# Shorter opening of the macaron kernel: a separate first layernorm on the vector engine, reordered first loads and weight splits, and a later wait for the low half in the three-pass matmuls

A Trainium2 kernel in raw Bass, reviewed for correctness before it was run.

## The reference

~~~python
import numpy as np
import jax
import jax.numpy as jnp
def _softmax(x, axis=-1):
    return jax.nn.softmax(x, axis=axis)
def _gelu(x):
    return jax.nn.gelu(x, approximate=True)
def _silu(x):
    return jax.nn.silu(x)
def _sigmoid(x):
    return jax.nn.sigmoid(x)
def _layernorm(x, axis=-1, eps=1e-05):
    m = jnp.mean(x, axis=axis, keepdims=True)
    v = jnp.var(x, axis=axis, keepdims=True)
    return (x - m) / jnp.sqrt(v + eps)
def _scatter_add(tgt, idx, src, axis=0):
    return tgt.at[idx].add(src)
def _segment_sum(src, seg, n):
    return jax.ops.segment_sum(src, seg, n)
kernel_name = 'mk_macaron_d1_jaxref_r8_19b785'
def setup_inputs(seed: int=0):
    np.random.seed(seed)
    _w = jnp.asarray
    def _L0_attn_setup():
        import jax, jax.numpy as jnp
        from jax import lax
        import numpy as np
        D_MODEL, D_INNER, D_STATE, D_CONV, DT_RANK = (128, 256, 16, 4, 64)
        B, L = (2, 128)
        key = jax.random.key(seed)
        ks = jax.random.split(key, 10)
        s = lambda *sh: 1.0 / np.sqrt(sh[0])
        return {'x': jax.random.normal(ks[0], (B, L, D_MODEL), jnp.float32), 'W_in': jax.random.normal(ks[1], (D_MODEL, 2 * D_INNER), jnp.float32) * s(D_MODEL), 'conv_w': jax.random.normal(ks[2], (D_INNER, D_CONV), jnp.float32) * s(D_CONV), 'conv_b': jax.random.normal(ks[3], (D_INNER,), jnp.float32) * 0.1, 'W_x': jax.random.normal(ks[4], (D_INNER, DT_RANK + 2 * D_STATE), jnp.float32) * s(D_INNER), 'W_dt': jax.random.normal(ks[5], (DT_RANK, D_INNER), jnp.float32) * s(DT_RANK), 'b_dt': jax.random.uniform(ks[6], (D_INNER,), jnp.float32, -4.0, -2.0), 'A_log': jnp.log(jnp.broadcast_to(jnp.arange(1, D_STATE + 1, dtype=jnp.float32), (D_INNER, D_STATE))), 'D_param': jnp.ones((D_INNER,), jnp.float32), 'W_out': jax.random.normal(ks[7], (D_INNER, D_MODEL), jnp.float32) * s(D_INNER)}
    _L0_attn_in = _L0_attn_setup()
    def _L0_ffn_setup():
        import jax, jax.numpy as jnp
        import numpy as np
        B, S, H = (2, 128, 128)
        E, F = (8, 512)
        GATE_TEMP = 0.1
        key = jax.random.key(seed)
        ks = jax.random.split(key, 6)
        s_h = 1.0 / np.sqrt(H)
        s_f = 1.0 / np.sqrt(F)
        return {'hidden_states': jax.random.normal(ks[0], (B, S, H), dtype=jnp.float32), 'w_router': jax.random.normal(ks[1], (H, E), dtype=jnp.float32) * s_h, 'w_gating': jax.random.normal(ks[2], (H, E), dtype=jnp.float32) * s_h, 'w_gate': jax.random.normal(ks[3], (E, H, F), dtype=jnp.float32) * s_h, 'w_up': jax.random.normal(ks[4], (E, H, F), dtype=jnp.float32) * s_h, 'w_down': jax.random.normal(ks[5], (E, F, H), dtype=jnp.float32) * s_f}
    _L0_ffn_in = _L0_ffn_setup()
    _d = {'L0_attn_x': _L0_attn_in['x'], 'L0_attn_W_in': _L0_attn_in['W_in'], 'L0_attn_conv_w': _L0_attn_in['conv_w'], 'L0_attn_conv_b': _L0_attn_in['conv_b'], 'L0_attn_W_x': _L0_attn_in['W_x'], 'L0_attn_W_dt': _L0_attn_in['W_dt'], 'L0_attn_b_dt': _L0_attn_in['b_dt'], 'L0_attn_A_log': _L0_attn_in['A_log'], 'L0_attn_D_param': _L0_attn_in['D_param'], 'L0_attn_W_out': _L0_attn_in['W_out'], 'L0_ffn_w_router': _L0_ffn_in['w_router'], 'L0_ffn_w_gating': _L0_ffn_in['w_gating'], 'L0_ffn_w_gate': _L0_ffn_in['w_gate'], 'L0_ffn_w_up': _L0_ffn_in['w_up'], 'L0_ffn_w_down': _L0_ffn_in['w_down']}
    _x0 = _d['L0_attn_x']
    _d['L0_attn_x'] = jax.random.normal(jax.random.fold_in(jax.random.key(seed), 1), (4, 1024, 128), dtype=_x0.dtype)
    del _x0
    return _d
def reference(L0_attn_x, L0_attn_W_in, L0_attn_conv_w, L0_attn_conv_b, L0_attn_W_x, L0_attn_W_dt, L0_attn_b_dt, L0_attn_A_log, L0_attn_D_param, L0_attn_W_out, L0_ffn_w_router, L0_ffn_w_gating, L0_ffn_w_gate, L0_ffn_w_up, L0_ffn_w_down):
    def _L0_attn_ref(x, W_in, conv_w, conv_b, W_x, W_dt, b_dt, A_log, D_param, W_out):
        import jax, jax.numpy as jnp
        from jax import lax
        import numpy as np
        D_MODEL, D_INNER, D_STATE, D_CONV, DT_RANK = (128, 256, 16, 4, 64)
        B, L = (2, 128)
        b, l, _ = x.shape
        d_inner, d_conv = conv_w.shape
        dt_rank = W_dt.shape[0]
        d_state = A_log.shape[1]
        xz = x @ W_in
        xs, z = jnp.split(xz, 2, axis=-1)
        xp = jnp.pad(xs, ((0, 0), (d_conv - 1, 0), (0, 0))).transpose(0, 2, 1)
        xc = lax.conv_general_dilated(xp, conv_w[:, None, :], (1,), 'VALID', feature_group_count=d_inner, dimension_numbers=('NCH', 'OIH', 'NCH'))
        xc = jax.nn.silu(xc.transpose(0, 2, 1) + conv_b)
        dbl = xc @ W_x
        dt = jax.nn.softplus(dbl[..., :dt_rank] @ W_dt + b_dt)
        Bm = dbl[..., dt_rank:dt_rank + d_state]
        Cm = dbl[..., dt_rank + d_state:]
        A = -jnp.exp(A_log)
        dA = jnp.exp(dt[..., None] * A)
        dBx = (dt * xc)[..., None] * Bm[:, :, None, :]
        def step(h, inp):
            dA_t, dBx_t, C_t = inp
            h = dA_t * h + dBx_t
            y = jnp.einsum('bdn,bn->bd', h, C_t)
            return (h, y)
        h0 = jnp.zeros((b, d_inner, d_state), x.dtype)
        _, ys = lax.scan(step, h0, (dA.transpose(1, 0, 2, 3), dBx.transpose(1, 0, 2, 3), Cm.transpose(1, 0, 2)))
        y = ys.transpose(1, 0, 2) + xc * D_param
        y = y * jax.nn.silu(z)
        return y @ W_out
    def _L0_ffn_ref(hidden_states, w_router, w_gating, w_gate, w_up, w_down):
        import jax, jax.numpy as jnp
        import numpy as np
        B, S, H = (2, 128, 128)
        E, F = (8, 512)
        GATE_TEMP = 0.1
        x = hidden_states
        router_probs = jax.nn.softmax(jnp.einsum('bsh,he->bse', x, w_router), axis=-1)
        gate_weights = jax.nn.softmax(jnp.einsum('bsh,he->bse', x, w_gating) / GATE_TEMP, axis=-1)
        g = jnp.einsum('bsh,ehf->ebsf', x, w_gate)
        u = jnp.einsum('bsh,ehf->ebsf', x, w_up)
        h = jax.nn.silu(g) * u
        expert_out = jnp.einsum('ebsf,efh->ebsh', h, w_down)
        cw = router_probs * gate_weights
        cw = cw / (jnp.sum(cw, axis=-1, keepdims=True) + 1e-09)
        out = jnp.einsum('ebsh,bse->bsh', expert_out, cw)
        return out
    x = L0_attn_x
    x = x + 0.5 * _L0_ffn_ref(_layernorm(x, axis=-1), L0_ffn_w_router, L0_ffn_w_gating, L0_ffn_w_gate, L0_ffn_w_up, L0_ffn_w_down)
    x = x + _L0_attn_ref(_layernorm(x, axis=-1), L0_attn_W_in, L0_attn_conv_w, L0_attn_conv_b, L0_attn_W_x, L0_attn_W_dt, L0_attn_b_dt, L0_attn_A_log, L0_attn_D_param, L0_attn_W_out)
    x = x + 0.5 * _L0_ffn_ref(_layernorm(x, axis=-1), L0_ffn_w_router, L0_ffn_w_gating, L0_ffn_w_gate, L0_ffn_w_up, L0_ffn_w_down)
    return x
_drawn_inputs = setup_inputs
def setup_inputs(seed=0):
    import zlib
    import numpy as np
    out = dict(_drawn_inputs(seed))
    spreads = {'L0_attn_D_param': (1.0, 0.2)}
    factors = {}
    for name, (base, spread) in spreads.items():
        noise = np.random.default_rng([zlib.crc32(name.encode()), seed]).standard_normal(out[name].shape)
        drawn = base * np.exp(spread * noise) if base else spread * noise
        out[name] = jnp.asarray(drawn.astype(out[name].dtype))
    for name, factor in factors.items():
        out[name] = (out[name] * factor).astype(out[name].dtype)
    return out
~~~

## The kernel before

This version passed the check below.

Parts that the change does not touch are left out, as marked.

~~~python
from contextlib import ExitStack
import numpy as np
import concourse.bass as bass
from concourse import mybir
ALU = mybir.AluOpType
ACT = mybir.ActivationFunctionType
AX = mybir.AxisListType
F32 = mybir.dt.float32
F32R = mybir.dt.float32r
P = 128
T = 512
NT = 8
SUB = T // P
E = 8
FC = 4
SLOTS = E * FC
NS = 16
RT = 64
LAG = 2
AHEAD = 2
NH = LAG + AHEAD + 1
XR = 5
NA = 3
NG = AHEAD + 1
NB = 4 - NG
HR = 4
BR = 3
EPS_LN = 1e-5
EPS_CW = 1e-9
ORDER = [(0, 0), (0, 1), (0, 2), (0, 3), (1, 0), (0, 4), (1, 1), (0, 5), (1, 2), (0, 6), (1, 3), (0, 7), (1, 4), (1, 5), (1, 6), (1, 7)]
NPOS = len(ORDER)
ENDS = (0, NPOS - 1)
POSITION = {kt: p for p, kt in enumerate(ORDER)}
PREP = 8
LATER = 20
LOADR = 7
LATE = 26
LEAD = 2.0
LAST = 2
CALM = 0.9
LATEST = 0.2
SIGNAL = {"pe": .14, "v": .12, "a": .15, "p": .1}
BURST = 2
def timetable():
# ... lines 45 to 47 left out
    def step(*what, after=0.0, **work):
# ... lines 49 to 52 left out
        return after
    def give(b, sem, value, at):
        free.append((at, b, (sem, value)))
        free.sort(key=lambda f: f[0])
    def until(at):
        while clock["pe"] < at:
            yield False
# ... lines 60 to 74 left out
        xn["lock"] = True
    def norm(b, what):
        while ln["lock"]:
            yield False
        ln["lock"] = True
        q = norms[0]
        norms[0] += 1
        yield from rows_of_x()
        yield from calm()
        at = step("ln_sum", q, b, xn["by"], what, after=clock["pe"], a=1.6)
        yield True
        yield from calm()
        at = step("ln_square", q, b, after=at, a=1.6, p=2.0)
        yield from until(at + .3)
        at = step("ln_x", q, b, after=at, a=1.5)
        ln["lock"] = False
        yield from until(at + 0.7)
        bk = yield from take()
        at = step("ln_t", q, bk, pe=.6)
        xn.update(by=("m_tr", q + 1), lock=False)
        return q, bk[0], at
    def prep(p):
        kind, t = ORDER[p]
        q, b, at = yield from norm(t % XR, ("x", t) if kind == 0 else ("x2", t))
# ... lines 99 to 282 left out
    turn, passed = [0], [0]
    def side(but=None):
        mamba_streams()
        for k in ("tail", "prep", "closing"):
# ... lines 287 to 293 left out
    def fill(at):
        while clock["v"] + 1.0 < at:
            mamba_streams()
            if advance("scans") is not True and advance("before") is not True:
                break
    def finish(k, there=lambda: False):
        while k in streams and not there():
            advance(k)
            if k in streams and not there():
                side(k)
                clock["pe"] += .3
    opening = prep(0)
    while not steps or steps[-1][0] != "ln_square":
        next(opening)
        clock["pe"] += .2
    step("w_split", 0, a=1.3, v=1.4)
    while next(opening) != "inputs":
        clock["pe"] += .2
    sil_at, h_at = {}, {}
    for i in range(AHEAD):
        at = step("first_g", i, pe=.69)
        sil_at[i] = step("silu", i, after=at, a=.52)
    run(opening)
    total = NPOS * SLOTS
    nd = 0
    for i in range(total):
        p, r = divmod(i, SLOTS)
        if i + AHEAD < total:
# ... lines 322 to 331 left out
            nd += 1
            if nd % SLOTS == 0:
                streams["tail"] = tail(nd // SLOTS - 1)
            elif nd % FC == 0:
                if nd % SLOTS == FC:
                    finish("prep")
                weigh(nd // FC - 1)
        if p == 0:
            if r % 4 == 0 and r // 4 + 1 < E:
                step("w_split", r // 4 + 1, a=1.3, v=1.4)
                if r // 4 + 4 < E:
                    step("w_load", r // 4 + 4)
            if r == 6:
                step("small_load")
            if r % 2 and 25 <= r <= 29:
                step("set", (r - 25) // 2, v=1.4)
        if r == LOADR and p + 1 < NPOS and ORDER[p + 1][0] == 0 and ORDER[p + 1][1] >= XR:
            step("x_load", ORDER[p + 1][1])
        if p + 1 < NPOS and r >= (PREP if p != 1 else LATER) and p + 1 not in prepared:
# ... lines 351 to 365 left out
class Waits:
    def __init__(self, engine):
        self.engine, self.passed = engine, {}
    def wait_ge(self, sem, value):
        if self.passed.get(id(sem), 0) < value:
            self.passed[id(sem)] = value
            self.engine.wait_ge(sem, value)
def macaron_program(nc, x, W_in, conv_w, conv_b, W_x, W_dt, b_dt, A_log, D_param, W_out,
                    w_router, w_gating, w_gate, w_up, w_down, const, out):
# ... lines 375 to 377 left out
    with ExitStack() as ctx:
        def sb(name, shape, dt=F32):
            return ctx.enter_context(nc.sbuf_tensor(name, shape, dt))
        WG = sb("WG", [P, 2, E, T], F32R)
        WU = sb("WU", [P, 2, E, T], F32R)
        WD = sb("WD", [P, E, FC, P])
        WI = sb("WI", [P, 2, T], F32R)
        WX = sb("WX", [P, 2, 96])
        WT = sb("WT", [P, 2, 256], F32R)
        WO = sb("WO", [P, 2, P])
        WR = sb("WR", [P, 16])
        CON = sb("CON", [P, P])
# ... lines 390 to 394 left out
        XT = sb("XT", [P, XR, SUB, P])
        XN = sb("XN", [P, SUB, P])
        XF = sb("XF", [P, T])
        XH = sb("XH", [P, 2, 2, T], F32R)
        YE = sb("YE", [P, 2, SUB, P])
        HB = sb("HB", [P, NH, T])
        nm = sb("nm", [P, SUB])
        sums = sb("sums", [P, SUB])
        squares = sb("squares", [P, SUB])
        mean = sb("mean", [P, SUB])
        rs = sb("rs", [P, SUB])
        ve = sb("ve", [P, SUB])
        mhalf = sb("mhalf", [P, SUB])
        lg = sb("lg", [P, SUB, 3, E])
        mx = sb("mx", [P, SUB, 2])
        zz = sb("zz", [P, SUB, 3])
        CW = sb("CW", [P, 2, SUB, E])
        sm = sb("sm", [P, SUB])
        BCD = nc.dram_tensor("BCD", [2, 2, NS, T], F32).ap()
        RM = sb("RM", [P, 3, T], F32R)
        DTI = RM[:, 2, :]
        BC = XN[:, :, :].rearrange("p j d -> p (j d)")
        BCB = sb("BCB", [P, BR, 2, T])
        XS = sb("XS", [P, 2, 2, T + 4])
        HT = sb("HT", [P, 2, 3])
        SZ = sb("SZ", [P, 2, 2, T])
        Y = sb("Y", [P, 2, 2, T])
        DX = sb("DX", [P, 2, 2, T + 1])
        DA = sb("DA", [P, NA, 2, T + 1])
        HS = sb("HS", [P, HR, 2, T + 8])
        car = sb("car", [P, 2, NS])
        PS = ctx.enter_context(nc.psum_tensor("PS", [P, 8, T], F32))
        ident = CON[:, 0:P]
        S = {}
        for n in ("c_small c_con c_acc c_y0 c_y1 c_bcd o_x init w_hi w_lo dv "
                  "m_g m_u m_dn m_tr m_lg m_win m_wx m_wt m_wo "
                  "a_sil a_sum a_mean a_sq a_xn a_car a_xf a_xh a_exp a_neg a_rmh a_win a_tap a_yc a_dbl a_abs a_relu a_sexp a_soft a_yd a_da "
                  "v_h v_sub v_norm v_cw v_ye v_mset v_rm v_halo v_cv v_bc v_db v_sc v_hc v_yz v_x2 v_dt v_dx v_y v_xl "
                  "p_ve p_rs p_nm").split():
            S[n] = ctx.enter_context(nc.semaphore(n))
        for b in range(BR):
            S[f"c_bc{b}"] = ctx.enter_context(nc.semaphore(f"c_bc{b}"))
        for t in range(NT):
            S[f"c_x{t}"] = ctx.enter_context(nc.semaphore(f"c_x{t}"))
        for e in range(E):
            for k in "gud":
                S[f"c_w{k}{e}"] = ctx.enter_context(nc.semaphore(f"c_w{k}{e}"))
        NCON, NSMALL = 3, 13
        def f32(ap):
            return ap.bitcast(F32)
        def bank(b):
            return PS[:, NG + 4 + b, :]
        stI = DA[:, 0, 0, 0:T]
        stT = DA[:, 0, 1, 192:448]
        def stage(e, k):
            return (HS[:, 0, k, 0:T], HS[:, 1, k, 0:T], HS[:, 2, k, 0:T], DX[:, 1, k, 0:T])[e % 4]
        def gate(i):
            return PS[:, i % NG, :]
        def up(i):
            return PS[:, NG + i % 2, :]
        def expert(g):
# ... lines 456 to 458 left out
        def wait_position(eng, p):
            if p in ENDS:
                eng.wait_ge(S["v_ye"], (p + 1) * E)
            else:
                eng.wait_ge(S["c_acc"], 16 * added(p, E))
        def carried(m):
            t, n = divmod(m, NS)
            return t // 2 * NS + n + 1
        def wait_count(eng, at):
            if at is not None:
                eng.wait_ge(S[at[0]], at[1])
        def wait_x(eng, what):
            kind, t = what
            if kind == "x":
# ... lines 473 to 475 left out
            else:
                eng.wait_ge(S["v_x2"], t + 1)
        block = ctx.enter_context(nc.Block())
        @block.sync
        def _(sy):
            wt = Waits(sy)
            def w_load(e):
                if e >= 4:
                    wt.wait_ge(S["w_lo"], 2 * (e - 4) + 1)
                sy.dma_start(stage(e, 0), w_gate[e]).then_inc(S[f"c_wg{e}"], 16)
                if e >= 4:
                    wt.wait_ge(S["w_lo"], 2 * (e - 4) + 2)
                sy.dma_start(stage(e, 1), w_up[e]).then_inc(S[f"c_wu{e}"], 16)
                sy.dma_start(WD[:, e, :, :], w_down[e].rearrange("(c p) n -> p c n", p=P)).then_inc(S[f"c_wd{e}"], 16)
            sy.dma_start(XT[:, 0, :, :], xf[0]).then_inc(S["c_x0"], 16)
            sy.dma_start(CON[:, :], const).then_inc(S["c_con"], 16)
            sy.dma_start(WR[:, 0:E], w_router).then_inc(S["c_con"], 16)
            sy.dma_start(WR[:, E:2 * E], w_gating).then_inc(S["c_con"], 16)
            for e in range(4):
                w_load(e)
                sy.dma_start(XT[:, e + 1, :, :], xf[e + 1]).then_inc(S[f"c_x{e + 1}"], 16)
            nout = 0
            for s in steps:
                if s[0] == "w_load":
                    w_load(s[1])
                elif s[0] == "small_load":
                    for dst, src in ((stI, W_in), (WX[:, :, :], W_x.rearrange("(k p) n -> p k n", p=P)),
                                     (stT[0:RT, :], W_dt), (stT[RT:2 * RT, :], W_dt),
                                     (WO[:, :, :], W_out.rearrange("(k p) n -> p k n", p=P)),
                                     (cw_t[:, :, :], conv_w.rearrange("(k p) n -> p k n", p=P)),
                                     (aneg[:, :, :], A_log.rearrange("(k p) n -> p k n", p=P))):
                        sy.dma_start(dst, src).then_inc(S["c_small"], 16)
                    for dst, v in ((cb_t, conv_b), (bdt_t, b_dt), (d_t, D_param)):
                        for k in range(2):
                            sy.dma_start(dst[:, k:k + 1], v.rearrange("(k p o) -> k p o", p=P, o=1)[k]).then_inc(S["c_small"], 16)
                elif s[0] == "bc_store":
                    t = s[1]
                    if t >= 2:
                        wt.wait_ge(S["v_hc"], (t - 1) * NS)
                    wt.wait_ge(S["a_dbl"], 2 * t + 2)
                    sy.dma_start(BCD[t % 2].rearrange("k n l -> (k n) l"), BC[RT:96, :]).then_inc(S["c_bcd"], 16)
                elif s[0] == "bc_load":
                    m = s[1]
                    t, n = divmod(m, NS)
                    wt.wait_ge(S["c_bcd"], 16 * (t + 1))
                    if m >= BR:
                        wt.wait_ge(S["v_hc"], m - BR + 1)
                    sy.dma_start(BCB[:, m % BR, :, :], BCD[t % 2, :, n:n + 1, :].rearrange("k n l -> n k l").broadcast_to([P, 2, T])
                                 ).then_inc(S[f"c_bc{m % BR}"], 16)
                elif s[0] == "x_load":
                    t = s[1]
                    if t >= XR:
                        wt.wait_ge(S["o_x"], 16 * (t - XR + 1))
                    sy.dma_start(XT[:, t % XR, :, :], xf[t]).then_inc(S[f"c_x{t}"], 16)
                elif s[0] == "out":
                    t = s[1]
                    wait_position(wt, POSITION[1, t])
                    if nout:
                        wt.wait_ge(S["o_x"], 16 * nout)
                    sy.dma_start(of[t], XT[:, t % XR, :, :]).then_inc(S["o_x"], 16)
                    nout += 1
            wt.wait_ge(S["o_x"], 16 * nout)
        @block.tensor
        def _(pe):
            wt = Waits(pe)
            def three(o, w, m, sem, first=True, last=True):
                pe.matmul(o, w[0], m[0], start=first, stop=False)
                pe.matmul(o, w[0], m[1], start=False, stop=False)
                z = pe.matmul(o, w[1], m[0], start=False, stop=last)
                if sem:
                    z.then_inc(S[sem], 1)
            for s in steps:
                k = s[0]
                if k == "ln_t":
                    _, q, (b, at) = s
                    wait_count(wt, at)
                    wt.wait_ge(S["a_xn"], q + 1)
                    wt.wait_ge(S["c_con"], 16 * NCON)
                    for j in range(SUB):
                        z = pe.transpose(bank(b)[:, j * P:(j + 1) * P], XN[:, j, :], ident)
                    z.then_inc(S["m_tr"], 1)
                elif k == "p_logits":
                    _, p, (b, at) = s
                    wait_count(wt, at)
                    wt.wait_ge(S["a_xf"], p + 1)
                    for j in range(SUB):
                        z = pe.matmul(bank(b)[:, j * 16:j * 16 + 16], XF[:, j * P:(j + 1) * P], WR[:, :],
                                      start=True, stop=True)
                    z.then_inc(S["m_lg"], 1)
                elif k == "first_g":
                    i = s[1]
                    p, r = divmod(i, SLOTS)
                    e, c = divmod(r, FC)
                    wt.wait_ge(S["w_lo"], 2 * e + 1)
                    wt.wait_ge(S["a_xh"], p + 1)
                    wt.wait_ge(S["v_xl"], p + 1)
                    if i >= NG:
                        wt.wait_ge(S["a_sil"], i - NG + 1)
                    cols = slice(c * P, (c + 1) * P)
                    three(gate(i), (WG[:, 0, e, cols], WG[:, 1, e, cols]), (XH[:, p % 2, 0, :], XH[:, p % 2, 1, :]), "m_g")
                elif k == "first":
                    i = s[1]
                    p, r = divmod(i, SLOTS)
                    e, c = divmod(r, FC)
                    wt.wait_ge(S["w_lo"], 2 * e + 2)
                    wt.wait_ge(S["a_xh"], p + 1)
                    wt.wait_ge(S["v_xl"], p + 1)
                    if i >= 2:
                        wt.wait_ge(S["v_h"], i - 1)
                    cols = slice(c * P, (c + 1) * P)
                    three(up(i), (WU[:, 0, e, cols], WU[:, 1, e, cols]), (XH[:, p % 2, 0, :], XH[:, p % 2, 1, :]), "m_u")
                elif k == "down":
                    i = s[1]
                    p, r = divmod(i, SLOTS)
                    e, c = divmod(r, FC)
                    g = p * E + e
                    if c == 0 and g >= 2:
                        wt.wait_ge(S["v_ye"], g - 1)
                    wt.wait_ge(S[f"c_wd{e}"], 16)
                    wt.wait_ge(S["v_h"], i + 1)
                    for j in range(SUB):
                        z = pe.matmul(expert(g)[:, j, :], HB[:, i % NH, j * P:(j + 1) * P], WD[:, e, c, :],
                                      start=c == 0 and j == 0, stop=c == FC - 1 and j == SUB - 1)
                    z.then_inc(S["m_dn"], 1)
                elif k == "b_in":
                    _, t, j, (b, at) = s
                    wait_count(wt, at)
                    wt.wait_ge(S["a_rmh"], t + 1)
                    wt.wait_ge(S["v_rm"], t + 1)
                    wt.wait_ge(S["v_mset"], 1)
                    cols = slice(j * P, (j + 1) * P)
                    three(bank(b), (WI[:, 0, cols], WI[:, 1, cols]), (RM[:, 0, :], RM[:, 1, :]), "m_win")
                elif k == "b_x":
                    _, t, (b, at), by = s
                    wait_count(wt, at)
                    wt.wait_ge(S["a_yc"], 2 * t + 2)
                    for j in range(2):
                        z = pe.matmul(bank(b)[0:96, :], WX[:, j, :], Y[:, t % 2, j, :], start=j == 0, stop=j == 1)
                    z.then_inc(S["m_wx"], 1)
                elif k == "b_dt":
                    _, t, j, (b, at) = s
                    wait_count(wt, at)
                    wt.wait_ge(S["a_dbl"], 2 * t + 1)
                    wt.wait_ge(S["v_bc"], t + 1)
                    pe.matmul(bank(b), WT[:, 0, j * P:(j + 1) * P], DTI, start=True, stop=False)
                    pe.matmul(bank(b), WT[:, 1, j * P:(j + 1) * P], DTI, start=False, stop=True).then_inc(S["m_wt"], 1)
                elif k == "s_out":
                    _, t, (b, at) = s
                    wait_count(wt, at)
                    wt.wait_ge(S["v_yz"], t + 1)
                    for j in range(SUB):
                        for c in range(2):
# ... lines 628 to 631 left out
        def _(v):
            wt = Waits(v)
            v.memset(mhalf[:, :], -0.5).then_inc(S["init"], 1)
            v.memset(DA[:, :, :, T], 1.0).then_inc(S["init"], 1)
            v.memset(DX[:, :, :, T], 0.0).then_inc(S["init"], 1)
            dv = 0
            def own(z):
                nonlocal dv
                z.then_inc(S["dv"], 1)
                dv += 1
            for s in steps:
                k = s[0]
                if k == "p_max":
                    _, p, b = s
                    l4 = bank(b)[:, 0:SUB * 16].rearrange("p (j g e) -> p j g e", j=SUB, g=2)
                    wt.wait_ge(S["m_lg"], p + 1)
                    own(v.tensor_reduce(mx[:, :, :], l4, AX.X, ALU.max))
                    wt.wait_ge(S["dv"], dv)
                    v.tensor_tensor(lg[:, :, 0:2, :], l4, mx[:, :, :].unsqueeze(3).broadcast_to([P, SUB, 2, E]),
                                    ALU.subtract).then_inc(S["v_sub"], 1)
                elif k == "p_norm":
                    p = s[1]
                    wt.wait_ge(S["a_exp"], p + 1)
                    own(v.tensor_tensor(lg[:, :, 2, :], lg[:, :, 0, :], lg[:, :, 1, :], ALU.mult))
                    wt.wait_ge(S["dv"], dv)
                    own(v.tensor_reduce(zz[:, :, :], lg[:, :, :, :], AX.X, ALU.add))
                elif k == "p_sum":
                    wt.wait_ge(S["dv"], dv)
                    own(v.scalar_tensor_tensor(out=sm[:, :], in0=zz[:, :, 0], scalar=EPS_CW, in1=zz[:, :, 1], op0=ALU.mult,
                                               op1=ALU.mult))
                    wt.wait_ge(S["dv"], dv)
                    own(v.tensor_tensor(sm[:, :], sm[:, :], zz[:, :, 2], ALU.add))
                elif k == "p_cw":
                    p = s[1]
                    wt.wait_ge(S["dv"], dv)
                    own(v.reciprocal(sm[:, :], sm[:, :]))
                    wt.wait_ge(S["dv"], dv)
                    v.scalar_tensor_tensor(out=CW[:, p % 2, :, :], in0=lg[:, :, 2, :], scalar=0.5,
                                               in1=sm[:, :].unsqueeze(2).broadcast_to([P, SUB, E]), op0=ALU.mult, op1=ALU.mult).then_inc(S["v_cw"], 1)
                elif k == "acc":
                    g = s[1]
                    p, e = divmod(g, E)
                    wt.wait_ge(S["m_dn"], FC * (g + 1))
                    wt.wait_ge(S["v_cw"], p + 1)
                    if e == E - 1 and p in ENDS:
                        wt.wait_ge(S["c_acc"], 16 * added(p, E - 1))
                        for j in range(SUB):
                            X = XT[:, ORDER[p][1] % XR, j, :]
                            z = v.scalar_tensor_tensor(out=X, in0=expert(g)[:, j, :], scalar=CW[:, p % 2, j, e:e + 1], in1=X,
                                                       op0=ALU.mult, op1=ALU.add)
                        z.then_inc(S["v_ye"], 1)
                    else:
                        n = added(p, e)
                        if n >= 2:
                            wt.wait_ge(S["c_acc"], 16 * (n - 1))
                        v.tensor_tensor(YE[:, n % 2, :, :], expert(g), CW[:, p % 2, :, e].unsqueeze(2).broadcast_to([P, SUB, P]),
                                        ALU.mult).then_inc(S["v_ye"], 1)
                elif k == "first":
                    i = s[1]
                    H = HB[:, i % NH, :]
                    wt.wait_ge(S["a_sil"], i + 1)
                    wt.wait_ge(S["m_u"], i + 1)
                    v.tensor_tensor(H, up(i), H, ALU.mult).then_inc(S["v_h"], 1)
                elif k == "w_split":
                    e = s[1]
                    for kk, W in enumerate((WG, WU)):
                        wt.wait_ge(S["w_hi"], 2 * e + kk + 1)
                        wt.wait_ge(S[f"c_w{'gu'[kk]}{e}"], 16)
                        v.tensor_tensor(W[:, 1, e, :], stage(e, kk), f32(W[:, 0, e, :]), ALU.subtract).then_inc(S["w_lo"], 1)
                elif k == "set":
                    kk = s[1]
                    wt.wait_ge(S["c_small"], 16 * NSMALL)
                    if kk < 2:
                        hi, lo, src = ((WI[:, 0, :], WI[:, 1, :], stI), (WT[:, 0, :], WT[:, 1, :], stT))[kk]
                        own(v.tensor_copy(hi, src))
                        wt.wait_ge(S["dv"], dv)
                        v.tensor_tensor(lo, src, f32(hi), ALU.subtract)
                    else:
                        wt.wait_ge(S["a_neg"], 1)
                        v.tensor_scalar(aneg[:, :, :], aneg[:, :, :], -1.0, None, ALU.mult).then_inc(S["v_mset"], 1)
                elif k == "b_xl":
                    _, t, q, b = s
                    xs = XS[:, t % 2, :, :]
                    wt.wait_ge(S["a_rmh"], t + 1)
                    wt.wait_ge(S["m_tr"], q + 1)
                    v.tensor_tensor(RM[:, 1, :], bank(b), f32(RM[:, 0, :]), ALU.subtract).then_inc(S["v_rm"], 1)
                    if t >= 2:
                        wt.wait_ge(S["a_da"], (t - 1) * NS)
                    if t % 2 == 0:
                        v.memset(xs[:, :, 0:3], 0.0).then_inc(S["v_halo"], 1)
                    else:
                        wt.wait_ge(S["v_halo"], 2 * t)
                        v.tensor_copy(xs[:, :, 0:3], HT[:, :, :]).then_inc(S["v_halo"], 1)
                elif k == "b_halo":
                    t = s[1]
                    wt.wait_ge(S["a_win"], 4 * t + 2)
                    wt.wait_ge(S["v_halo"], 2 * t + 1)
                    v.tensor_copy(HT[:, :, :], XS[:, t % 2, :, T:T + 3]).then_inc(S["v_halo"], 1)
                elif k == "b_conv":
                    _, t, q, j = s
# ... lines 732 to 771 left out
                elif k == "s_scan":
# ... lines 773 to 779 left out
                    H = HS[:, m % HR, j, 0:w]
                    v.tensor_tensor_scan(H, DA[:, m % NA, j, 0:w], H, car[:, j, n:n + 1] if t % 2 else 0.0,
                                         ALU.mult, ALU.add).then_inc(S["v_sc"], 1)
                elif k == "s_hc":
                    _, t, n = s
                    m = t * NS + n
                    H = HS[:, m % HR, :, 0:T]
                    wt.wait_ge(S["v_sc"], 2 * m + 2)
                    wt.wait_ge(S[f"c_bc{m % BR}"], 16 * (m // BR + 1))
                    v.tensor_tensor(H, BCB[:, m % BR, 1, :].unsqueeze(1).broadcast_to([P, 2, T]), H, ALU.mult).then_inc(S["v_hc"], 1)
                elif k == "s_yz":
                    t = s[1]
# ... lines 792 to 795 left out
                    if t == NT - 1:
                        for k, m in enumerate(range(NT * NS - LAST, NT * NS)):
                            wt.wait_ge(S["v_hc"], m + 1)
                            if k:
                                wt.wait_ge(S["v_y"], k)
                            v.tensor_tensor(y, y, HS[:, m % HR, :, 0:T], ALU.add).then_inc(S["v_y"], 1)
                        wt.wait_ge(S["v_y"], LAST)
                    v.tensor_tensor(y, y, SZ[:, t % 2, :, :], ALU.mult).then_inc(S["v_yz"], 1)
                elif k == "s_add":
                    _, t, b = s
                    X = XT[:, t % XR, :, :].rearrange("p j d -> p (j d)")
                    wt.wait_ge(S["m_wo"], t + 1)
                    v.tensor_tensor(X, X, bank(b), ALU.add).then_inc(S["v_x2"], 1)
        @block.scalar
        def _(a):
            wt = Waits(a)
            for s in steps:
                k = s[0]
                if k == "w_split":
                    e = s[1]
                    for kk, W in enumerate((WG, WU)):
                        wt.wait_ge(S[f"c_w{'gu'[kk]}{e}"], 16)
                        a.activation(W[:, 0, e, :], stage(e, kk), ACT.Copy).then_inc(S["w_hi"], 1)
                elif k == "ln_sum":
                    _, q, b, at, what = s
                    wait_x(wt, what)
                    wait_count(wt, at)
                    for j in range(SUB):
                        z = a.activation(XN[:, j, :], XT[:, b, j, :], ACT.Copy, accum_out=sums[:, j:j + 1])
                    z.then_inc(S["a_sum"], 1)
                elif k == "ln_square":
                    _, q, b = s
                    wt.wait_ge(S["a_sum"], q + 1)
                    a.activation(mean[:, :], sums[:, :], ACT.Copy, scale=-1.0 / P).then_inc(S["a_mean"], 1)
                    wt.wait_ge(S["a_mean"], q + 1)
                    for j in range(SUB):
                        z = a.activation(XN[:, j, :], XT[:, b, j, :], ACT.Square, bias=mean[:, j:j + 1], accum_out=squares[:, j:j + 1])
                    z.then_inc(S["a_sq"], 1)
                elif k == "ln_x":
                    _, q, b = s
                    wt.wait_ge(S["p_nm"], q + 1)
                    for j in range(SUB):
                        z = a.activation(XN[:, j, :], XT[:, b, j, :], ACT.Identity, bias=nm[:, j:j + 1], scale=rs[:, j:j + 1])
                    z.then_inc(S["a_xn"], 1)
                elif k == "p_xf":
                    _, p, b = s
                    if p:
                        wt.wait_ge(S["m_lg"], p)
                    a.activation(XF[:, :], bank(b), ACT.Copy).then_inc(S["a_xf"], 1)
                elif k == "p_xh":
                    _, p, q, b = s
                    wt.wait_ge(S["m_tr"], q + 1)
                    if p >= 2:
                        wt.wait_ge(S["m_u"], (p - 1) * SLOTS)
                    a.activation(XH[:, p % 2, 0, :], bank(b), ACT.Copy).then_inc(S["a_xh"], 1)
                elif k == "p_exp":
                    p = s[1]
                    wt.wait_ge(S["v_sub"], p + 1)
                    a.activation(lg[:, :, 0, :], lg[:, :, 0, :], ACT.Exp)
                    a.activation(lg[:, :, 1, :], lg[:, :, 1, :], ACT.Exp, scale=10.0).then_inc(S["a_exp"], 1)
                elif k == "silu":
                    i = s[1]
                    if i >= NH:
                        wt.wait_ge(S["m_dn"], i - NH + 1)
                    wt.wait_ge(S["m_g"], i + 1)
                    a.activation(HB[:, i % NH, :], gate(i), ACT.Silu).then_inc(S["a_sil"], 1)
                elif k == "set" and s[1] == 2:
                    wt.wait_ge(S["c_small"], 16 * NSMALL)
                    a.activation(aneg[:, :, :], aneg[:, :, :], ACT.Exp).then_inc(S["a_neg"], 1)
                elif k == "b_xn":
                    _, t, q, b = s
                    wt.wait_ge(S["m_tr"], q + 1)
                    wt.wait_ge(S["m_win"], 4 * t)
                    a.activation(RM[:, 0, :], bank(b), ACT.Copy).then_inc(S["a_rmh"], 1)
                elif k == "b_in":
                    _, t, j, (b, at) = s
# ... lines 872 to 903 left out
                elif k == "b_soft":
# ... lines 905 to 907 left out
                    a.preload_act_table_set("natural_log_exp_and_others")
                    a.activation(dx, dx, ACT.Exp, scale=-1.0).then_inc(S["a_sexp"], 1)
                    wt.wait_ge(S["a_sexp"], t + 1)
                    a.activation(dx, dx, ACT.Ln, bias=1.0).then_inc(S["a_soft"], 1)
                elif k == "b_y":
                    t = s[1]
                    wt.wait_ge(S["v_dx"], t + 1)
                    for j in range(2):
                        y = Y[:, t % 2, j, :]
                        z = a.activation(y, y, ACT.Copy, scale=d_t[:, j:j + 1])
                    z.then_inc(S["a_yd"], 1)
                elif k == "s_da":
                    wt.wait_ge(S["v_mset"], 1)
                    for m in range(s[1], s[1] + BURST):
                        t, n = divmod(m, NS)
                        wt.wait_ge(S["v_dt"], t + 1)
                        if m >= NA:
                            wt.wait_ge(S["v_sc"], 2 * (m - NA + 1))
                        for j in range(2):
                            z = a.activation(DA[:, m % NA, j, 0:T], XS[:, t % 2, j, 3:3 + T], ACT.Exp, scale=aneg[:, j, n:n + 1])
                        z.then_inc(S["a_da"], 1)
                elif k == "s_car":
                    _, t, n = s
                    m = t * NS + n
                    wt.wait_ge(S["v_sc"], 2 * m + 2)
                    a.activation(car[:, :, n], HS[:, m % HR, :, T], ACT.Copy).then_inc(S["a_car"], 1)
        @block.gpsimd
        def _(gp):
            wt = Waits(gp)
            for s in steps:
                k = s[0]
                if k == "ln_square":
                    _, q, b = s
                    wt.wait_ge(S["a_sq"], q + 1)
                    wt.wait_ge(S["init"], 3)
                    gp.tensor_scalar(ve[:, :], squares[:, :], 1.0 / P, EPS_LN, ALU.mult, ALU.add).then_inc(S["p_ve"], 1)
                    wt.wait_ge(S["p_ve"], q + 1)
                    gp.tensor_tensor(rs[:, :], ve[:, :], mhalf[:, :], ALU.pow).then_inc(S["p_rs"], 1)
                    wt.wait_ge(S["p_rs"], q + 1)
                    gp.tensor_tensor(nm[:, :], mean[:, :], rs[:, :], ALU.mult).then_inc(S["p_nm"], 1)
                elif k == "acc":
                    g = s[1]
                    p, e = divmod(g, E)
                    if e == E - 1 and p in ENDS:
                        continue
                    n = added(p, e)
                    wt.wait_ge(S["v_ye"], g + 1)
                    if n:
                        wt.wait_ge(S["c_acc"], 16 * n)
                    gp.dma_start(XT[:, ORDER[p][1] % XR, :, :], YE[:, n % 2, :, :], accum_op=ALU.add).then_inc(S["c_acc"], 16)
                elif k == "s_hc":
                    _, t, n = s
                    m = t * NS + n
                    if m >= NT * NS - LAST:
                        continue
                    wt.wait_ge(S["v_hc"], m + 1)
                    if n == 0:
                        wt.wait_ge(S["a_yd"], t + 1)
                    for j in range(2):
                        if m:
                            wt.wait_ge(S[f"c_y{j}"], 16 * m)
                        gp.dma_start(Y[:, t % 2, j, :], HS[:, m % HR, j, 0:T], accum_op=ALU.add).then_inc(S[f"c_y{j}"], 16)
_INS = ['L0_attn_x', 'L0_attn_W_in', 'L0_attn_conv_w', 'L0_attn_conv_b', 'L0_attn_W_x', 'L0_attn_W_dt', 'L0_attn_b_dt',
        'L0_attn_A_log', 'L0_attn_D_param', 'L0_attn_W_out', 'L0_ffn_w_router', 'L0_ffn_w_gating', 'L0_ffn_w_gate',
# ... lines 972 to 974 left out
def kernel(**inputs):
# ... lines 976 to 979 left out
    for name in _INS:
        a = np.ascontiguousarray(inputs[name])
        arrays[f"in_{name}_dram"] = a
        args.append(nc.dram_tensor(f"in_{name}_dram", a.shape, mybir.dt.from_np(a.dtype), kind="ExternalInput").ap())
    c = _constants()
    arrays["in_const_dram"] = c
    args.append(nc.dram_tensor("in_const_dram", c.shape, F32, kind="ExternalInput").ap())
    args.append(nc.dram_tensor("out_0_dram", (4, 1024, P), F32, kind="ExternalOutput").ap())
# ... lines 988 to 991 left out
~~~

## The change

The change shortens the time before the first expert matmul. The first layernorm takes its statistics with `bn_stats` and `bn_aggr` on the vector engine and shares the normalisation between vector and scalar, while later norms keep the scalar path with semaphore counts shifted by one. The first expert's gate weights are loaded and split ahead of its up weights, and the router weights get their own semaphore. The split-precision matmul now runs its two passes over the high half first and waits for the low half of the moving operand only before the third pass.

~~~diff
--- before.py
+++ after.py
@@ -80,14 +80,19 @@
         q = norms[0]
         norms[0] += 1
         yield from rows_of_x()
         yield from calm()
-        at = step("ln_sum", q, b, xn["by"], what, after=clock["pe"], a=1.6)
-        yield True
-        yield from calm()
-        at = step("ln_square", q, b, after=at, a=1.6, p=2.0)
-        yield from until(at + .3)
-        at = step("ln_x", q, b, after=at, a=1.5)
+        if q == 0:
+            at = step("ln_first", b, what, after=4.0, v=1.5, p=1.2)
+            yield "first"
+            at = step("ln_first_x", b, after=at, v=.7, a=.9)
+        else:
+            at = step("ln_sum", q, b, xn["by"], what, after=clock["pe"], a=1.6)
+            yield True
+            yield from calm()
+            at = step("ln_square", q, b, after=at, a=1.6, p=2.0)
+            yield from until(at + .3)
+            at = step("ln_x", q, b, after=at, a=1.5)
         ln["lock"] = False
         yield from until(at + 0.7)
         bk = yield from take()
         at = step("ln_t", q, bk, pe=.6)
@@ -302,14 +307,14 @@
             if k in streams and not there():
                 side(k)
                 clock["pe"] += .3
     opening = prep(0)
-    while not steps or steps[-1][0] != "ln_square":
-        next(opening)
+    while next(opening) != "first":
         clock["pe"] += .2
-    step("w_split", 0, a=1.3, v=1.4)
+    step("w_split", 0, (0,), a=.6, v=.7)
     while next(opening) != "inputs":
         clock["pe"] += .2
+    step("w_split", 0, (1,), a=.6, v=.7)
     sil_at, h_at = {}, {}
     for i in range(AHEAD):
         at = step("first_g", i, pe=.69)
         sil_at[i] = step("silu", i, after=at, a=.52)
@@ -337,9 +342,9 @@
                     finish("prep")
                 weigh(nd // FC - 1)
         if p == 0:
             if r % 4 == 0 and r // 4 + 1 < E:
-                step("w_split", r // 4 + 1, a=1.3, v=1.4)
+                step("w_split", r // 4 + 1, (0, 1), a=1.3, v=1.4)
                 if r // 4 + 4 < E:
                     step("w_load", r // 4 + 4)
             if r == 6:
                 step("small_load")
@@ -401,8 +406,10 @@
         nm = sb("nm", [P, SUB])
         sums = sb("sums", [P, SUB])
         squares = sb("squares", [P, SUB])
         mean = sb("mean", [P, SUB])
+        stats = sb("stats", [P, SUB, 6])
+        mv = sb("mv", [P, SUB, 2])
         rs = sb("rs", [P, SUB])
         ve = sb("ve", [P, SUB])
         mhalf = sb("mhalf", [P, SUB])
         lg = sb("lg", [P, SUB, 3, E])
@@ -425,12 +432,12 @@
         car = sb("car", [P, 2, NS])
         PS = ctx.enter_context(nc.psum_tensor("PS", [P, 8, T], F32))
         ident = CON[:, 0:P]
         S = {}
-        for n in ("c_small c_con c_acc c_y0 c_y1 c_bcd o_x init w_hi w_lo dv "
+        for n in ("c_small c_con c_wr c_acc c_y0 c_y1 c_bcd o_x init w_hi w_lo dv "
                   "m_g m_u m_dn m_tr m_lg m_win m_wx m_wt m_wo "
                   "a_sil a_sum a_mean a_sq a_xn a_car a_xf a_xh a_exp a_neg a_rmh a_win a_tap a_yc a_dbl a_abs a_relu a_sexp a_soft a_yd a_da "
-                  "v_h v_sub v_norm v_cw v_ye v_mset v_rm v_halo v_cv v_bc v_db v_sc v_hc v_yz v_x2 v_dt v_dx v_y v_xl "
+                  "v_h v_sub v_norm v_cw v_ye v_mset v_rm v_halo v_cv v_bc v_db v_sc v_hc v_yz v_x2 v_dt v_dx v_y v_xl v_ve v_nm v_xn "
                   "p_ve p_rs p_nm").split():
             S[n] = ctx.enter_context(nc.semaphore(n))
         for b in range(BR):
             S[f"c_bc{b}"] = ctx.enter_context(nc.semaphore(f"c_bc{b}"))
@@ -438,9 +445,9 @@
             S[f"c_x{t}"] = ctx.enter_context(nc.semaphore(f"c_x{t}"))
         for e in range(E):
             for k in "gud":
                 S[f"c_w{k}{e}"] = ctx.enter_context(nc.semaphore(f"c_w{k}{e}"))
-        NCON, NSMALL = 3, 13
+        NSMALL = 13
         def f32(ap):
             return ap.bitcast(F32)
         def bank(b):
             return PS[:, NG + 4 + b, :]
@@ -487,13 +494,17 @@
                     wt.wait_ge(S["w_lo"], 2 * (e - 4) + 2)
                 sy.dma_start(stage(e, 1), w_up[e]).then_inc(S[f"c_wu{e}"], 16)
                 sy.dma_start(WD[:, e, :, :], w_down[e].rearrange("(c p) n -> p c n", p=P)).then_inc(S[f"c_wd{e}"], 16)
             sy.dma_start(XT[:, 0, :, :], xf[0]).then_inc(S["c_x0"], 16)
+            sy.dma_start(stage(0, 0), w_gate[0]).then_inc(S["c_wg0"], 16)
             sy.dma_start(CON[:, :], const).then_inc(S["c_con"], 16)
-            sy.dma_start(WR[:, 0:E], w_router).then_inc(S["c_con"], 16)
-            sy.dma_start(WR[:, E:2 * E], w_gating).then_inc(S["c_con"], 16)
+            sy.dma_start(stage(0, 1), w_up[0]).then_inc(S["c_wu0"], 16)
+            sy.dma_start(WR[:, 0:E], w_router).then_inc(S["c_wr"], 16)
+            sy.dma_start(WR[:, E:2 * E], w_gating).then_inc(S["c_wr"], 16)
+            sy.dma_start(WD[:, 0, :, :], w_down[0].rearrange("(c p) n -> p c n", p=P)).then_inc(S["c_wd0"], 16)
             for e in range(4):
-                w_load(e)
+                if e:
+                    w_load(e)
                 sy.dma_start(XT[:, e + 1, :, :], xf[e + 1]).then_inc(S[f"c_x{e + 1}"], 16)
             nout = 0
             for s in steps:
                 if s[0] == "w_load":
@@ -537,28 +548,30 @@
             wt.wait_ge(S["o_x"], 16 * nout)
         @block.tensor
         def _(pe):
             wt = Waits(pe)
-            def three(o, w, m, sem, first=True, last=True):
-                pe.matmul(o, w[0], m[0], start=first, stop=False)
-                pe.matmul(o, w[0], m[1], start=False, stop=False)
-                z = pe.matmul(o, w[1], m[0], start=False, stop=last)
-                if sem:
-                    z.then_inc(S[sem], 1)
+            def three(o, w, m, low, sem):
+                pe.matmul(o, w[0], m[0], start=True, stop=False)
+                pe.matmul(o, w[1], m[0], start=False, stop=False)
+                wt.wait_ge(S[low[0]], low[1])
+                pe.matmul(o, w[0], m[1], start=False, stop=True).then_inc(S[sem], 1)
             for s in steps:
                 k = s[0]
                 if k == "ln_t":
                     _, q, (b, at) = s
                     wait_count(wt, at)
                     wt.wait_ge(S["a_xn"], q + 1)
-                    wt.wait_ge(S["c_con"], 16 * NCON)
+                    wt.wait_ge(S["c_con"], 16)
                     for j in range(SUB):
+                        if q == 0 and j == 2:
+                            wt.wait_ge(S["v_xn"], 1)
                         z = pe.transpose(bank(b)[:, j * P:(j + 1) * P], XN[:, j, :], ident)
                     z.then_inc(S["m_tr"], 1)
                 elif k == "p_logits":
                     _, p, (b, at) = s
                     wait_count(wt, at)
                     wt.wait_ge(S["a_xf"], p + 1)
+                    wt.wait_ge(S["c_wr"], 32)
                     for j in range(SUB):
                         z = pe.matmul(bank(b)[:, j * 16:j * 16 + 16], XF[:, j * P:(j + 1) * P], WR[:, :],
                                       start=True, stop=True)
                     z.then_inc(S["m_lg"], 1)
@@ -567,24 +580,24 @@
                     p, r = divmod(i, SLOTS)
                     e, c = divmod(r, FC)
                     wt.wait_ge(S["w_lo"], 2 * e + 1)
                     wt.wait_ge(S["a_xh"], p + 1)
-                    wt.wait_ge(S["v_xl"], p + 1)
                     if i >= NG:
                         wt.wait_ge(S["a_sil"], i - NG + 1)
                     cols = slice(c * P, (c + 1) * P)
-                    three(gate(i), (WG[:, 0, e, cols], WG[:, 1, e, cols]), (XH[:, p % 2, 0, :], XH[:, p % 2, 1, :]), "m_g")
+                    three(gate(i), (WG[:, 0, e, cols], WG[:, 1, e, cols]), (XH[:, p % 2, 0, :], XH[:, p % 2, 1, :]),
+                          ("v_xl", p + 1), "m_g")
                 elif k == "first":
                     i = s[1]
                     p, r = divmod(i, SLOTS)
                     e, c = divmod(r, FC)
                     wt.wait_ge(S["w_lo"], 2 * e + 2)
                     wt.wait_ge(S["a_xh"], p + 1)
-                    wt.wait_ge(S["v_xl"], p + 1)
                     if i >= 2:
                         wt.wait_ge(S["v_h"], i - 1)
                     cols = slice(c * P, (c + 1) * P)
-                    three(up(i), (WU[:, 0, e, cols], WU[:, 1, e, cols]), (XH[:, p % 2, 0, :], XH[:, p % 2, 1, :]), "m_u")
+                    three(up(i), (WU[:, 0, e, cols], WU[:, 1, e, cols]), (XH[:, p % 2, 0, :], XH[:, p % 2, 1, :]),
+                          ("v_xl", p + 1), "m_u")
                 elif k == "down":
                     i = s[1]
                     p, r = divmod(i, SLOTS)
                     e, c = divmod(r, FC)
@@ -600,12 +613,11 @@
                 elif k == "b_in":
                     _, t, j, (b, at) = s
                     wait_count(wt, at)
                     wt.wait_ge(S["a_rmh"], t + 1)
-                    wt.wait_ge(S["v_rm"], t + 1)
                     wt.wait_ge(S["v_mset"], 1)
                     cols = slice(j * P, (j + 1) * P)
-                    three(bank(b), (WI[:, 0, cols], WI[:, 1, cols]), (RM[:, 0, :], RM[:, 1, :]), "m_win")
+                    three(bank(b), (WI[:, 0, cols], WI[:, 1, cols]), (RM[:, 0, :], RM[:, 1, :]), ("v_rm", t + 1), "m_win")
                 elif k == "b_x":
                     _, t, (b, at), by = s
                     wait_count(wt, at)
                     wt.wait_ge(S["a_yc"], 2 * t + 2)
@@ -640,9 +652,30 @@
                 z.then_inc(S["dv"], 1)
                 dv += 1
             for s in steps:
                 k = s[0]
-                if k == "p_max":
+                if k == "ln_first":
+                    _, b, what = s
+                    wait_x(wt, what)
+                    for j in range(SUB):
+                        z = v.bn_stats(stats[:, j, :], XT[:, b, j, :])
+                    own(z)
+                    wt.wait_ge(S["dv"], dv)
+                    for j in range(SUB):
+                        z = v.bn_aggr(mv[:, j, :], stats[:, j, :])
+                    own(z)
+                    wt.wait_ge(S["dv"], dv)
+                    v.tensor_scalar(ve[:, :], mv[:, :, 1], EPS_LN, None, ALU.add).then_inc(S["v_ve"], 1)
+                elif k == "ln_first_x":
+                    b = s[1]
+                    wt.wait_ge(S["p_rs"], 1)
+                    v.scalar_tensor_tensor(out=nm[:, :], in0=mv[:, :, 0], scalar=-1.0, in1=rs[:, :], op0=ALU.mult,
+                                           op1=ALU.mult).then_inc(S["v_nm"], 1)
+                    wt.wait_ge(S["v_nm"], 1)
+                    for j in range(2, SUB):
+                        z = v.tensor_scalar(XN[:, j, :], XT[:, b, j, :], rs[:, j:j + 1], nm[:, j:j + 1], ALU.mult, ALU.add)
+                    z.then_inc(S["v_xn"], 1)
+                elif k == "p_max":
                     _, p, b = s
                     l4 = bank(b)[:, 0:SUB * 16].rearrange("p (j g e) -> p j g e", j=SUB, g=2)
                     wt.wait_ge(S["m_lg"], p + 1)
                     own(v.tensor_reduce(mx[:, :, :], l4, AX.X, ALU.max))
@@ -693,9 +726,10 @@
                     wt.wait_ge(S["m_u"], i + 1)
                     v.tensor_tensor(H, up(i), H, ALU.mult).then_inc(S["v_h"], 1)
                 elif k == "w_split":
                     e = s[1]
-                    for kk, W in enumerate((WG, WU)):
+                    for kk in s[2]:
+                        W = (WG, WU)[kk]
                         wt.wait_ge(S["w_hi"], 2 * e + kk + 1)
                         wt.wait_ge(S[f"c_w{'gu'[kk]}{e}"], 16)
                         v.tensor_tensor(W[:, 1, e, :], stage(e, kk), f32(W[:, 0, e, :]), ALU.subtract).then_inc(S["w_lo"], 1)
                 elif k == "set":
@@ -812,11 +846,18 @@
             for s in steps:
                 k = s[0]
                 if k == "w_split":
                     e = s[1]
-                    for kk, W in enumerate((WG, WU)):
+                    for kk in s[2]:
+                        W = (WG, WU)[kk]
                         wt.wait_ge(S[f"c_w{'gu'[kk]}{e}"], 16)
                         a.activation(W[:, 0, e, :], stage(e, kk), ACT.Copy).then_inc(S["w_hi"], 1)
+                elif k == "ln_first_x":
+                    b = s[1]
+                    wt.wait_ge(S["v_nm"], 1)
+                    for j in range(2):
+                        z = a.activation(XN[:, j, :], XT[:, b, j, :], ACT.Identity, bias=nm[:, j:j + 1], scale=rs[:, j:j + 1])
+                    z.then_inc(S["a_xn"], 1)
                 elif k == "ln_sum":
                     _, q, b, at, what = s
                     wait_x(wt, what)
                     wait_count(wt, at)
@@ -824,17 +865,17 @@
                         z = a.activation(XN[:, j, :], XT[:, b, j, :], ACT.Copy, accum_out=sums[:, j:j + 1])
                     z.then_inc(S["a_sum"], 1)
                 elif k == "ln_square":
                     _, q, b = s
-                    wt.wait_ge(S["a_sum"], q + 1)
+                    wt.wait_ge(S["a_sum"], q)
                     a.activation(mean[:, :], sums[:, :], ACT.Copy, scale=-1.0 / P).then_inc(S["a_mean"], 1)
-                    wt.wait_ge(S["a_mean"], q + 1)
+                    wt.wait_ge(S["a_mean"], q)
                     for j in range(SUB):
                         z = a.activation(XN[:, j, :], XT[:, b, j, :], ACT.Square, bias=mean[:, j:j + 1], accum_out=squares[:, j:j + 1])
                     z.then_inc(S["a_sq"], 1)
                 elif k == "ln_x":
                     _, q, b = s
-                    wt.wait_ge(S["p_nm"], q + 1)
+                    wt.wait_ge(S["p_nm"], q)
                     for j in range(SUB):
                         z = a.activation(XN[:, j, :], XT[:, b, j, :], ACT.Identity, bias=nm[:, j:j + 1], scale=rs[:, j:j + 1])
                     z.then_inc(S["a_xn"], 1)
                 elif k == "p_xf":
@@ -935,14 +976,18 @@
         def _(gp):
             wt = Waits(gp)
             for s in steps:
                 k = s[0]
-                if k == "ln_square":
+                if k == "ln_first":
+                    wt.wait_ge(S["v_ve"], 1)
+                    wt.wait_ge(S["init"], 3)
+                    gp.tensor_tensor(rs[:, :], ve[:, :], mhalf[:, :], ALU.pow).then_inc(S["p_rs"], 1)
+                elif k == "ln_square":
                     _, q, b = s
-                    wt.wait_ge(S["a_sq"], q + 1)
+                    wt.wait_ge(S["a_sq"], q)
                     wt.wait_ge(S["init"], 3)
                     gp.tensor_scalar(ve[:, :], squares[:, :], 1.0 / P, EPS_LN, ALU.mult, ALU.add).then_inc(S["p_ve"], 1)
-                    wt.wait_ge(S["p_ve"], q + 1)
+                    wt.wait_ge(S["p_ve"], q)
                     gp.tensor_tensor(rs[:, :], ve[:, :], mhalf[:, :], ALU.pow).then_inc(S["p_rs"], 1)
                     wt.wait_ge(S["p_rs"], q + 1)
                     gp.tensor_tensor(nm[:, :], mean[:, :], rs[:, :], ALU.mult).then_inc(S["p_nm"], 1)
                 elif k == "acc":
~~~

## The check

The check is the build for the chip, then a run in the instruction-level simulator with its race detector on. The run must end, and the outputs must be finite and agree with the reference within bounds. The ways it can end:

A. it passes
B. a data race: two accesses to the same memory (SBUF, PSUM or DRAM) that nothing orders, a PSUM bank conflict among them
C. a semaphore race: a wait that different increments can meet, or an increment or clear that is not ordered with a wait and can change what the wait sees
D. deadlock or hang: instructions wait on each other for ever, whether the build finds the cycle, the simulator stops, or the run times out
E. NaN or inf turns up in an output or on the way
F. wrong values: finite, but they differ from the reference by more than the check allows
G. a read of memory that was never written or still holds another tile's data, or an access out of bounds
H. the build refuses the kernel: no space, an operand or instruction that the hardware rules do not allow, or a check of the builder such as low-precision accumulation
I. the chip stops the program with an error

## The review, before the run

**Semaphore counts after the first norm leaves the common path.** `ln_first` and `ln_first_x` do not increment `a_sum`, `a_mean`, `a_sq`, `p_ve` or `p_nm`. Norm q ≥ 1 is therefore the q-th increment of each, and all five waits were changed to `q`. `p_rs` is incremented in `ln_first`, so its wait stays at `q + 1`. `a_xn` is incremented by scalar in `ln_first_x`, and `m_tr` by `ln_t`, so both keep `q + 1`. All consistent.

**First norm, link by link.**
- Vector waits for x through `wait_x`. The `own` calls and `dv` waits separate `bn_stats`, `bn_aggr` and the write of `ve`.
- GpSimd waits `v_ve` and `init` 3 before the `pow`. Vector waits `p_rs` 1 before writing `nm`, then waits `v_nm` before reading it back.
- Scalar waits only `v_nm`. That carries `rs` (through `p_rs`) and the load of `XT` (through vector's wait).
- `bn_aggr` gives mean and population variance, as the reference uses. `nm` is −mean·rs, so x·rs + nm is right.

**XN.** Scalar writes j = 0, 1 and vector writes j = 2, 3. PE waits `a_xn` 1, then `v_xn` 1 at `q == 0 and j == 2`. All four blocks are written before they are read.

**Reuse of XN, rs, nm and ve at q = 1.** Scalar's `ln_sum` waits on `xn["by"]`, set to `("m_tr", q + 1)`. The transposes counted there followed `v_xn`, so vector's reads are finished. GpSimd rewrites `ve`, `rs` and `nm` only after `a_sq` 1, which is later still. The accumulate DMA into `XT` slot 0 waits `v_ye`, which vector signals after its own reads and after an `m_dn` that follows scalar's.

**Weight splits.** Expert 0 is split as `(0,)` then `(1,)`, and the rest as `(0, 1)`, so `w_hi` and `w_lo` rise in the old order. `first_g` needs `w_lo` 1, and the up matmul needs 2. Scalar's copy waits on `c_wg0` or `c_wu0`. `w_load(0)` is unrolled and skipped under `if e`, so nothing is loaded twice.

**Load semaphores.** `c_con` now counts one DMA (wait 16). `c_wr` counts two and is waited at its total of 32 before `p_logits`. No partial count is accepted.

**`three`.** The start flag stays on the first pass. The increment is on the third pass, which is the one that reads `m[1]`. `m_g`, `m_u` and `m_win` therefore still imply that both halves of the moving operand have been read. `p_xh` waits `m_u` and `b_xn` waits `m_win` before rewriting the high halves; `b_xl` follows through `a_rmh`. All shown calls have the new signature, and nothing on PE runs between the passes.

**Least trusted place: `b_in`.** NB = 4 − 3 = 1, so `bank(b)` is always bank 7. `b_xl` reads the transposed x there while `b_in` is about to write the same bank. Before, the explicit `v_rm` wait preceded every pass; now two passes run ahead of it. Safety rests on `wait_count(wt, at)`, with `at` coming from an unshown `give`. If that were `a_rmh`, PE would write under vector's read. With one bank in a pool shared by several streams, the release already had to name the last reader for any other taker, so `v_rm` is the likely value. `p_logits` waits for its bank through its own `wait_count(wt, at)`, so its bank never relied on the moved wait.

**Deadlock.** Each new wait is met by an earlier entry of `steps`, by the same engine's earlier instruction, or by an unconditional load. `"first"` is yielded only for q = 0, inside `opening`.

**Space and names.** `stats` and `mv` add 128 bytes per partition to roughly 204 KiB, below the 208 KiB that the Trainium skill's SBUF page calls usable. There are about 102 semaphores, against the 256 on the core, of which some are reserved. `NCON` is removed and has no other use in the shown code.

**Numerics.** Only the order of the three fp32 sums and the arithmetic of the first norm change.

A 82%, B 8%, C 1%, D 2%, E 1%, F 2%, G 1%, H 3%, I 0%

Forecast: A

## The result

The version passed the check. It also gave the right result on a Trainium2 chip.

## Which parts matter

Each of these was run through the same check:

- the change without its part at lines 816 to 944 (from `for kk, W in enumerate((WG, WU)):`) of the kernel before: deadlocked ("DeadlockException: Deadlock detected! / simulate(): machine quiescent with 21 timeline(s) still parked — deadlock: /   core 0 I-11156: parked on SemWait { wait: SyncWait { sync_type: semaphore, id: 115, ant_name: Some("m_tr"), wait_mode: sem_ge_imm, wait_value: Some(1), wait_reg: None }, receive_overhead_ns: 8 }")

## Why

The first norm is the riskiest place, because it spreads work that scalar and GpSimd shared over vector, GpSimd and scalar, and takes q = 0 out of the counts of the common path.

**Order of the opening.** In `steps`, `ln_first` comes first, then `("w_split", 0, (0,))`, `ln_first_x` and `ln_t`.
- Vector sets `v_ve` in `ln_first`, then splits the first gate weights. That split waits `w_hi` 1 from scalar, which waits only on the load `c_wg0`.
- GpSimd answers `v_ve` 1 with the `pow` and `p_rs`. Vector in `ln_first_x` waits `p_rs` 1 and sets `v_nm`.
- Scalar waits `v_nm` 1, writes blocks 0 and 1 of `XN`, and sets `a_xn`. Vector writes blocks 2 and 3 and sets `v_xn`.
- PE waits both before the transposes that need them. No wait points back to a later entry.

**The run with a part left out.** It took away the scalar and GpSimd side and kept the vector side. Vector's `ln_first_x` then waits `p_rs` 1, whose first increment was GpSimd's `ln_first`. PE's `ln_t` waits `a_xn` 1, whose first increment was scalar's `ln_first_x`. PE stands before its first increment of `m_tr`, so any later wait for `m_tr` 1 is parked. That is the wait in the message. The engine is not named there; scalar's `p_xh`, which waits `m_tr` at q + 1 = 1, fits.

**Counts from q = 1.** `a_sum`, `a_mean`, `a_sq`, `p_ve` and `p_nm` get no increment in the first norm, so norm q sees its q-th increment and waits for `q`. `a_xn`, `m_tr` and `p_rs` are incremented in the first norm and stay at `q + 1`. Had `a_sum` kept `q + 1`, scalar would wait at q = 1 for 2 after its own single increment and hang (not run alone).

**XN split over two writers.** At q = 0 `a_xn` covers only two blocks. `if q == 0 and j == 2: wt.wait_ge(S["v_xn"], 1)` orders the others. Without it, PE could read blocks 2 and 3 unordered or unwritten (not run).

**Reuse at q = 1.** GpSimd rewrites `ve`, `rs` and `nm` from `a_sq` 1 on. Scalar's `ln_sum` is given `xn["by"]`, which the first norm sets to `("m_tr", q + 1)`. The transposes behind `m_tr` follow `v_xn`, so vector's reads are over; scalar's own reads lie earlier in its queue.

**`three`.** The one pass that reads `m[1]` now comes last, after the wait on `low`, and carries the increment. `m_g`, `m_u` and `m_win` still say that both halves have been read. An increment left on an earlier pass would have let the readers of the result start before the third pass was done (not run). `start=True` stays on the first pass only.

**`b_in`.** `NB` is 1, so `b_xl` reads bank 7 while `b_in` is next to write a tile from the same pool. The explicit `v_rm` wait now stands before the third pass only. Among the printed waits of `b_in`, `wait_count(wt, at)` is the one left to order the earlier passes; a wait in an earlier PE step could do it too. The race detector found no fault, so something does, but which semaphore `at` names is not visible.

**Loads.** `c_con` is waited at its total of 16 and `c_wr` at its total of 32, so no partial count is accepted.

The evidence does not settle how much time the change saves, nor which of the waits have slack.

## On a chip

The version also gave the right result on a Trainium2 chip, so the values are confirmed there. One right run does not cover every timing of the engines: the Trainium skill's PSUM page says that a collision in one bank and quadrant can return wrong data, near the edge of the overlap even without an error, and the order at `b_in` rests on code that is left out. No chip timing is shown, so the shorter opening is unmeasured.

## The review in hindsight

The forecast was right. Two steps decided it. One sorted the semaphores by whether the first norm increments them, giving `q` for five and `q + 1` for `a_xn`, `m_tr` and `p_rs`. The other followed the first norm engine by engine to "All four blocks are written before they are read."

The run with the scalar and GpSimd part removed bears out that chain: with the first increments of `a_xn` and `p_rs` gone, `m_tr` 1 is never reached.

The place it trusted least, `b_in` on the single bank, was well chosen. The review said openly that safety there rested on the unshown value of `at` and inferred that `v_rm` was likely. The pass shows that the race detector found these accesses ordered, but does not confirm that name.

The one thin spot is the deadlock paragraph. "Each new wait is met by an earlier entry of `steps`" is stated without walking the engine queues through the split, where vector waits `w_hi` between `ln_first` and `ln_first_x`. The walk finds no cycle, so the conclusion holds. The sentence itself is not exact: GpSimd's wait on `v_ve` and scalar's on `v_nm` are met by vector's part of the same entry, which does not wait for theirs.

## What to carry to other kernels

When the first trip of a repeated stage gets its own path, list every semaphore of the stage and decide for each whether the special trip increments it; where it does not, later waits drop by one trip's increment, and where it does, check that it adds as much as an ordinary trip. Change all engines of that path together: the run with scalar and GpSimd left on the old path deadlocked before the first transpose was signalled. Where a wait moves later inside a group of matmuls, check what else it ordered, above all reads of the PSUM bank that the earlier passes now write.
